# A change to a kernel

A Trainium2 kernel in raw Bass. Each change is traced through the code before it is run; then its result is given, and at the end why.

## The inputs

From the reference program:

~~~python
kernel_name = 'mk_conv_attn_hybrid_d2_conv_nhwc128_a3e8ec'
~~~

The reference program's inputs, by name, type and shape:

~~~text
x: float32 [8, 56, 56, 128]
L0_conv_w_in: float32 [128, 128]
L0_conv_b_in: float32 [128]
L0_conv_dw_w: float32 [128, 1, 3, 3]
L0_conv_dw_b: float32 [128]
L0_conv_bn_g: float32 [128]
L0_conv_bn_b: float32 [128]
L0_conv_bn_m: float32 [128]
L0_conv_bn_v: float32 [128]
L0_conv_w_off: float32 [128, 72]
L0_conv_b_off: float32 [72]
L0_conv_w_msk: float32 [128, 36]
L0_conv_b_msk: float32 [36]
L0_conv_w_out: float32 [128, 128]
L0_conv_b_out: float32 [128]
L0_conv_ln1_g: float32 [128]
L0_conv_ln1_b: float32 [128]
L0_conv_w_fc1: float32 [128, 512]
L0_conv_b_fc1: float32 [512]
L0_conv_w_fc2: float32 [512, 128]
L0_conv_b_fc2: float32 [128]
L0_conv_ln2_g: float32 [128]
L0_conv_ln2_b: float32 [128]
L0_conv_gamma1: float32 [128]
L0_conv_gamma2: float32 [128]
L1_attn_Wq: float32 [128, 128]
L1_attn_Wk: float32 [128, 128]
L1_attn_Wv: float32 [128, 128]
L1_ffn_router_w: float32 [128, 8]
L1_ffn_router_b: float32 [8]
L1_ffn_expert_w: float32 [8, 128, 128]
L1_ffn_expert_b: float32 [8, 128]
~~~

## The kernel

This version passes the check below. Parts that the changes do not touch are left out, as marked.

~~~python
from contextlib import ExitStack
import concourse.bass as bass
from concourse import mybir
F32 = mybir.dt.float32
I32 = mybir.dt.int32
U32 = mybir.dt.uint32
ALU = mybir.AluOpType
ACT = mybir.ActivationFunctionType
AX = mybir.AxisListType
C = 128
IMG = 56
PAD = IMG + 2
TOK = IMG * IMG
ROWS = 8
CH = ROWS * IMG
NJ = IMG // ROWS
TT = 112
NT = CH // TT
G = 4
CG = C // G
P9 = 9
GP = G * P9
CORNERS = 4
POS = IMG + 1
BLK = 7
# ... lines 26 to 31 stand in the diff
PRIMED = 16
RING = 4
HID = 4 * C
NH = HID // C
NE = 8
NEG = -1.0e30
PT_BANKS = (6, 3)
FC1_BANKS = (6, 3)
K_BANK = 6
ROUTE_BANK = 3
WTS_BANK = 2
EXPERT_BANKS = (4, 5, 6)
MAGIC = 1597463007.0
class Steps:
    def __init__(self, eng, sem):
        self.eng, self.sem, self.n = eng, sem, 0
    def did(self, ins):
        ins.then_inc(self.sem, 1)
        self.n += 1
        return ins
    def wait(self):
        self.eng.wait_ge(self.sem, self.n)
    def restart(self):
        self.wait()
        self.eng.sem_clear(self.sem)
        self.n = 0
def per_parity(j):
    return (NJ + 1) // 2 if j % 2 == 0 else NJ // 2
def build(nc, x, w, consts, out):
    N = x.shape[0]
    NTOK = N * TOK
    TILES = NTOK // 128
    SLOTS = TILES // BLK
    PAIR_TILES = 2 * TOK // 128
    PAIRS = N // 2
    assert N % 2 == 0 and PAIRS >= 3 and TILES % RING == 0 and TILES == PAIRS * SLOTS2 * BLK
    table = nc.dram_tensor("column_table", (TABLES * POS * G * PAD, 2 * CG), F32).ap()
    idx_d = nc.dram_tensor("corner_index", (NTOK, GP), U32).ap()
    wts_d = nc.dram_tensor("corner_weight", (NTOK, GP * CORNERS), F32).ap()
    tok_d = nc.dram_tensor("tokens", (NTOK, C), F32).ap()
    ctx = ExitStack()
    def sb(name, shape, dt=F32):
        return ctx.enter_context(nc.sbuf_tensor(name, shape, dt))
    def sem(name):
        return ctx.enter_context(nc.semaphore(name))
    with ctx:
        bank = [ctx.enter_context(nc.psum_tensor(f"bank{i}", [128, 512], F32)) for i in range(8)]
        ident = sb("ident", [128, 128])
        diag = sb("diag", [C, P9, C])
        w_in = sb("w_in", [C, C])
        w_om = sb("w_om", [C, 3 * GP])
        w_out = sb("w_out", [C, C])
        w_fc1 = sb("w_fc1", [C, HID])
        w_fc2 = sb("w_fc2", [C, NH, C])
        b_fc1 = sb("b_fc1", [C, NH])
        wq = sb("wq", [C, C])
        wk = sb("wk", [C, C])
        wv = sb("wv", [C, C])
        w_rt = sb("w_rt", [C, NE])
        w_ex = sb("w_ex", [C, NE, C])
        b_ex = sb("b_ex", [NE, C])
        cols = sb("cols", [C, 5 + P9])
# ... lines 94 to 100 left out
        b_om = sb("b_om", [TT, 3 * GP])
        grid = sb("grid", [TT, 2, NT, GP])
        gidx = sb("gidx", [TT, NT * GP])
        ioff = sb("ioff", [TT, N])
# ... lines 105 to 107 left out
        xpad = sb("xpad", [C, PAD, PAD])
# ... lines 109 to 111 left out
        idx_s = sb("idx_s", [TT, 2, NT * GP], U32)
        wts_s = sb("wts_s", [TT, 2, NT * GP * CORNERS])
        ring = sb("ring", [128, RING, GP * CORNERS, CG])
        x0 = ring[0:TT].rearrange("p r e c -> p (r e c)")[:, 0:NJ * NT * C]\
            .rearrange("p (j t c) -> p j t c", j=NJ, c=C)
        proj0 = ring[0:TT].rearrange("p r e c -> p (r e c)")[:, NJ * NT * C:2 * NJ * NT * C]\
            .rearrange("p (j t c) -> p j t c", j=NJ, c=C)
        idx_r = sb("idx_r", [128, RING, GP], U32)
        wts_r = sb("wts_r", [128, RING, GP * CORNERS])
        y = sb("y", [128, 2, C])
        yT = sb("yT", [128, 128])
        z = sb("z", [128, BLK, C])
        x1 = sb("x1", [128, BLK, C])
        st = sb("st", [128, BLK, 6])
        mv = sb("mv", [128, BLK, 2])
        nwt = sb("nwt", [128, 6, BLK])
        seed = sb("seed", [128, BLK], I32)
        tin = sb("tin", [TT, 2, NT, C])
# ... lines 130 to 147 left out
        o = sb("o", [TT, NT, C])
        arena = sb("arena", [128, 14 * NT * GP + 3 * NT * G + 2 * (NE + 1) * C])
        S = arena[0:TT, 0:NJ * CH].rearrange("p (c n) -> p c n", c=NJ)
        ng = NT * GP
        pos, above, low, frac, my = (
            arena[0:TT, 2 * ng * k:2 * ng * (k + 1)].rearrange("p (a e) -> p a e", a=2) for k in range(5))
        rnd = arena[0:TT, 10 * ng:12 * ng].bitcast(I32).rearrange("p (a e) -> p a e", a=2)
        spot = arena[0:TT, 12 * ng:13 * ng]
        msk = arena[0:TT, 13 * ng:14 * ng]
        mred = arena[0:TT, 14 * ng:14 * ng + 3 * NT * G].rearrange("p (a e) -> p a e", a=3)
        hid = arena[:, 0:NH * 512].rearrange("p (m n) -> p m n", m=NH)
        x1T = arena[:, NH * 512:NH * 512 + BLK * 128]
        gamma = z[:, 0:2, :]
        x1s = arena[:, NH * 512 + BLK * 128:NH * 512 + 2 * BLK * 128].rearrange("p (k c) -> p k c", k=BLK)
        picked = arena[0:TT, 14 * ng + 3 * NT * G:].rearrange("p (b e c) -> p b e c", b=2, c=C)
        wts_p = bank[WTS_BANK][:, 0:GP * CORNERS]
        zeros = v[0:PAD, 0:2, :].rearrange("p g d -> p (g d)")
        cst_in = sem("cst_in")
        border_out = sem("border_out")
        x_in = [sem(f"x_in{i}") for i in range(2)]
# ... lines 168 to 173 stand in the diff
        ident_in = sem("ident_in")
        w_in_in = sem("w_in_in")
        b_in_in = sem("b_in_in")
        cols_in = sem("cols_in")
        w_om_in = sem("w_om_in")
        b_om_in = sem("b_om_in")
        gathered = [sem(f"gathered{i}") for i in range(RING)]
        xb_in = [sem(f"xb_in{i}") for i in range(2)]
        tok_out = [sem(f"tok_out{i}") for i in range(2)]
        tok_in = [sem(f"tok_in{i}") for i in range(2)]
        o_out = sem("o_out")
        zeroed = sem("zeroed")
        pad_zeroed = sem("pad_zeroed")
        consts_made = sem("consts_made")
        f_turned = sem("f_turned")
        f_padded = sem("f_padded")
        f_flat = sem("f_flat")
        f_projected = sem("f_projected")
        f_proj_kept = sem("f_proj_kept")
        f_convolved = sem("f_convolved")
# ... lines 194 to 216 left out
        x2_made = sem("x2_made")
# ... lines 218 to 230 left out
        t1_made = sem("t1_made")
        xm_made = sem("xm_made")
        xm_turned = sem("xm_turned")
        xmT_kept = sem("xmT_kept")
        route_made = sem("route_made")
        route_shifted = sem("route_shifted")
        route_exp = sem("route_exp")
        gate_made = sem("gate_made")
        gate_turned = sem("gate_turned")
        bias_made = sem("bias_made")
        picked_made = sem("picked_made")
        gT_kept = sem("gT_kept")
        experts_made = sem("experts_made")
        experts_read = sem("experts_read")
        o_made = sem("o_made")
        dve_steps = sem("dve_steps")
        dve_passed = sem("dve_passed")
        SC, SH, TMP = 0, 1, 2
        BV, BG, BB, BM, DB, DW = range(6)
        table_v = table.rearrange("(n y g x) (b d) -> n y g x b d", n=TABLES, y=POS, g=G, x=PAD, b=2)
        x_ch = x.rearrange("n (j t r) w c -> n j (r w) t c", j=NJ, t=NT, r=2)
        x_tok = x.rearrange("n h w c -> (n h w) c")
        idx_ch = idx_d.rearrange("(n j t p) e -> n j p t e", n=N, j=NJ, t=NT)
        wts_ch = wts_d.rearrange("(n j t p) e -> n j p t e", n=N, j=NJ, t=NT)
        idx_t = idx_d.rearrange("(t p) e -> t p e", p=128)
        wts_t = wts_d.rearrange("(t p) e -> t p e", p=128)
        x_slot = x_tok.rearrange("(s k p) c -> s p k c", k=BLK, p=128)
        tok_slot = tok_d.rearrange("(s k p) c -> s p k c", k=BLK, p=128)
        tok_pair = tok_d.rearrange("(s h t p) c -> s h p t c", h=2, t=NT, p=TT)
        out_ch = out.rearrange("n h w c -> (n h w) c").rearrange("(n j t p) c -> n j p t c", n=N, j=NJ, t=NT)
        NCONST = [0]
        BORDERS = 4
        def zero_borders(eng, n, count):
            for y0, below in ((0, 0), (POS - 1, 1)):
                eng.dma_start(table_v[n, y0, :, 1:1 + IMG, below].rearrange("g x d -> x g d"),
                              zeros[0:IMG, 0:G * CG].rearrange("p (g d) -> p g d", g=G)).then_inc(count, 16)
            for x_ in (0, PAD - 1):
                eng.dma_start(table_v[n, :, :, x_].rearrange("y g b d -> y g (b d)"),
                              zeros[0:POS, :].rearrange("p (g d) -> p g d", g=G)).then_inc(count, 16)
        STORES = 16 * CORNERS
        def primed(eng, sems):
            for x_ in sems:
                eng.sem_inc(x_, FIRST)
        def units(i, j, q):
            return i * (2 * NJ * (NJ + 1)) + 2 * j * (j + 1) + q * (j + 1)
        def units_below(i, j, q):
            return i * (2 * NJ * (NJ - 1)) + 2 * j * (j - 1) + q * j
# ... lines 278 to 283 stand in the diff
            if isinstance(i, int) and i == 0:
                return []
            return [0, 1] if j == 0 else [j + 1] if j + 1 < NJ else []
        def proj_bank(i, c):
            return (3, 6)[c % 2] if isinstance(i, int) and i == 0 else 3
        def keys(j, c, q):
            return (q + 1) * TT if c == j else CH
        def turned(p, f):
            i, j = 2 * p + f // NJ, f % NJ
            return i * NJ + (min(j + 1, NJ) if j else 0)
        def timeline(eng, first_image, tile, attention, experts_front, mlp):
            def attended(p, a):
                return 2 * p + a // NJ, a % NJ
            def slots(p):
                fixed = isinstance(p, int)
                for n in range(SLOTS2):
                    s = p * SLOTS2 + n
                    fronts = [2 * n + LEAD + h for h in range(2)]
                    live = [not (fixed and f + 2 * NJ * p >= N * NJ) for f in fronts]
                    last = fixed and p == PAIRS - 1 and n == SLOTS2 - 1
                    for h, (k0, k1) in enumerate(PARTS):
# ... lines 305 to 307 left out
                        first, second, third, between = (
                            ((p, n, 1), (p, n, 2), (p, n, 3), (p, n, 4)),
                            ((p, n, 5), None, (p, n, 6), (p, n, BLK)))[h]
                        if last:
                            first, second, third, between = (
                                (None, (p, n, 1), (p, n, 2), None),
                                (None, (p, n, 4), (p, n, 5), None))[h]
                        if att:
                            attention(i, j, h, s, (p, fronts[h]), first, second)
                        else:
                            tile(*first)
# ... lines 319 to 321 left out
                        if last:
                            tile(p, n, k1 - 1)
                        mlp(s, n, h, last, (p, fronts[h] + 1), g + 1 if att else 0, between)
# ... lines 325 to 329 left out
            with eng.Fori(1, PAIRS - 1) as p:
# ... lines 331 to 337 left out
        def _(sp):
# ... lines 339 to 343 left out
            for c in range(2, NJ):
                sp.dma_start(x0[:, c], x_ch[0, c]).then_inc(x0_in[c], 16)
            def load_x(i, c):
                sp.wait_ge(f_turned, FIRST + i * NJ + max(c - 1, 0))
                sp.sem_inc(passed, 1)
                sp.dma_start(xin[:, c % 2], x_ch[i, c]).then_inc(x_in[c % 2], 16)
            def fill_table(i, c):
                source = proj0[:, c] if isinstance(i, int) and i == 0 else proj[:, c % 2]
                sp.wait_ge(f_proj_kept, FIRST + i * NJ + c + 1)
                sp.sem_inc(passed, 1)
                for below in range(2):
                    for half in range(2):
                        y0 = ROWS * c + 1 - below + half * NT
                        sp.dma_start(table_v[i % TABLES, y0:y0 + NT, :, 1:1 + IMG, below]
                                     .rearrange("t g x d -> x (t g) d"),
                                     source[half * IMG:(half + 1) * IMG].rearrange("p t (g d) -> p (t g) d", g=G))\
                            .then_inc(table_out[c % 2], 16)
            def store_corners(i, j):
                sp.wait_ge(f_iw_made, FIRST + i * NJ + j + 1)
                sp.sem_inc(passed, 1)
                sp.dma_start(idx_ch[i, j], idx_s[:, j % 2].rearrange("p (t e) -> p t e", t=NT))\
                    .then_inc(iw_out[j % 2], 16)
                sp.dma_start(wts_ch[i, j], wts_s[:, j % 2].rearrange("p (t e) -> p t e", t=NT))\
                    .then_inc(iw_out[j % 2], 16)
            def first_image():
                for c in range(NJ):
                    if c == NJ - 2:
                        store_corners(0, 0)
                        sp.dma_start(b_out[:, :], w["b_out"].partition_broadcast(128)).then_inc(tok_out[0], 16)
                        sp.dma_start(b_fc2[:, :], w["b_fc2"].partition_broadcast(128)).then_inc(tok_out[1], 16)
                        sp.dma_start(lower[:, :], consts["lower"]).then_inc(o_out, 16)
                    fill_table(0, c)
                sp.wait_ge(iw_out[0], PRIMED + 32)
                for r in range(3):
                    ring_load(0, r)
                for half in range(2):
                    load_residual(0, half)
            def load_residual(s, half):
                k0, k1 = PARTS[half]
                sp.dma_start(x1[:, k0:k1, :], x_slot[s, :, k0:k1]).then_inc(xb_in[half], 16)
            def front(p, f):
                i, j = 2 * p + f // NJ, f % NJ
                i1, fresh = {0: (i, (2, 3)), 1: (i, (4,)), 2: (i, (5,)), 3: (i, (6,)), 5: (i + 1, (0, 1))}\
                    .get(j, (i, ()))
                if not (isinstance(i1, int) and (i1 == 0 or i1 >= N)):
                    for c in fresh:
                        load_x(i1, c)
                for c in turned_in(i, j):
                    fill_table(i, c)
                store_corners(i, j)
                if isinstance(i, int) and i == 0 and j == 1:
                    sp.wait_ge(iw_out[1], PRIMED + 32)
                    ring_load(0, 3)
            def image_ready(i):
                for par in range(2):
                    sp.wait_ge(table_out[par], (i + 1) * (STORES * per_parity(par)))
                    sp.sem_inc(passed, 1)
                    sp.wait_ge(iw_out[par], PRIMED + (i + 1) * (32 * per_parity(par)))
                    sp.sem_inc(passed, 1)
            def ring_load(p, t):
                r = (p * PAIR_TILES + t) % RING
                sp.wait_ge(ring_free, p * PAIR_TILES + t + 1)
                sp.sem_inc(passed, 1)
                if not (isinstance(p, int) and p * PAIR_TILES + t == 0):
                    sp.wait_ge(iw_in, (p * PAIR_TILES + t) * 32)
                    sp.sem_inc(passed, 1)
                sp.dma_start(idx_r[:, bass.ds(r, 1)].rearrange("p o e -> p (o e)"), idx_t[p * PAIR_TILES + t])\
                    .then_inc(iw_in, 16)
                sp.dma_start(wts_r[:, bass.ds(r, 1)].rearrange("p o e -> p (o e)"), wts_t[p * PAIR_TILES + t])\
                    .then_inc(iw_in, 16)
            def tile(p, n, k):
                t = n * BLK + k + RING
                if isinstance(p, int) and p * PAIR_TILES + t >= TILES:
                    return
                if isinstance(p, int) and p * PAIR_TILES + t == RING:
                    image_ready(0)
                    sp.wait_ge(table_zeroed, 16 * BORDERS * (TABLES - 1))
                if t == PAIR_TILES // 2:
                    image_ready(2 * p + 1)
# ... lines 423 to 428 stand in the diff
                if second:
                    tile(*second)
            def mlp(s, n, half, last, fronts, n_att, between):
                k0, k1 = PARTS[half]
                if between:
# ... lines 434 to 448 stand in the diff
                if third:
                    tile(*third)
                if unit:
                    i, j = unit
                    sp.wait_ge(o_made, FIRST + i * NJ + j + 1)
                    sp.sem_inc(passed, 1)
                    sp.dma_start(out_ch[i, j], o[:, :, :]).then_inc(o_out, 16)
            timeline(sp, first_image, tile, attention, experts_front, mlp)
            sp.wait_ge(o_out, PRIMED + 16 * N * NJ)
        @block.gpsimd
        def _(pool):
            def const(dst, src):
                pool.dma_start(dst, src).then_inc(cst_in, 16)
                NCONST[0] += 1
            pool.memset(zeros, 0.0).then_inc(zeroed, 1)
            pool.wait_ge(zeroed, 1)
            pool.dma_start(gidx[:, :], consts["gidx"]).then_inc(gathered[RING - 1], 16)
            zero_borders(pool, 0, border_out)
            with nc.allow_non_contiguous_dma("constants"):
                const(w_out[:, :], w["w_out"])
                const(w_fc1[:, :], w["w_fc1"])
                const(w_fc2[:, :, :], w["w_fc2"].rearrange("(m p) c -> p m c", p=C))
                const(b_fc1[:, :], w["b_fc1"].rearrange("(m p) -> p m", p=C))
                for k, (g_, a_, c_) in enumerate((("gamma1", "ln1_g", "ln1_b"), ("gamma2", "ln2_g", "ln2_b"))):
                    const(gamma[:, k, :], w[g_].partition_broadcast(128))
                    const(ln_a[:, k, :], w[a_].partition_broadcast(128))
                    const(ln_c[:, k, :], w[c_].partition_broadcast(128))
                const(wq[:, :], w["Wq"])
                const(wk[:, :], w["Wk"])
                const(wv[:, :], w["Wv"])
                const(w_rt[:, :], w["router_w"])
                const(w_ex[:, :, :], w["expert_w"].rearrange("e d c -> d e c"))
                const(b_ex[:, :], w["expert_b"])
                const(causal[:, :], consts["causal"])
                const(b_rt[:, :], w["router_b"].partition_broadcast(TT))
            for n in range(1, TABLES):
                zero_borders(pool, n, table_zeroed)
# ... lines 486 to 511 stand in the diff
            primed(act, (f_padded, f_flat, f_hidden, f_mask_exp, yT_kept, x1T_kept, hid_kept, xnT_kept, qkv_kept, s_copied,
                         p_made, pT_kept[0], xmT_kept, route_exp, gT_kept, picked_made, wts_kept))
            with nc.allow_non_contiguous_dma("constants"):
                act.dma_start(cols[:, :], w["cols"]).then_inc(cols_in, 16)
                act.dma_start(w_om[:, :], w["w_om"]).then_inc(w_om_in, 16)
                act.dma_start(b_om[:, :], w["b_om"].partition_broadcast(TT)).then_inc(b_om_in, 16)
                act.dma_start(grid[:, :, :, :], consts["grid"].rearrange("p (a t e) -> p a t e", a=2, t=NT))\
                    .then_inc(iw_out[0], 16)
                act.dma_start(ioff[:, :], consts["ioff"]).then_inc(iw_out[1], 16)
            act.wait_ge(pad_zeroed, 1)
            def tile(p, n, k):
                if follows(k):
                    turned_tile(p * PAIR_TILES + n * BLK + k - 1)
                if isinstance(p, int) and p == 0 and n == 0 and k == 0:
                    keep_weights(p, n, k)
                keep_weights(p, n, k + 1)
            def keep_weights(p, n, k):
                t = p * PAIR_TILES + n * BLK + k
                if isinstance(p, int) and t >= TILES:
                    return
                act.wait_ge(iw_in, t * 32 + 32)
                act.wait_ge(weighted, FIRST + t)
                act.activation(wts_p, wts_r[:, bass.ds(t % RING, 1)].rearrange("p o e -> p (o e)"), ACT.Copy)\
                    .then_inc(wts_kept, 1)
            def turned_tile(t):
                act.wait_ge(y_turned, FIRST + t + 1)
                act.activation(yT[:, :], bank[7][:, 0:128], ACT.Copy).then_inc(yT_kept, 1)
            def mlp(s, n, half, last, fronts, n_att, between):
                k0, k1 = PARTS[half]
                cols_ = (k1 - k0) * 128
                turned_tile(s * BLK + k1 - 1)
                act.wait_ge(x1_turned, FIRST + s * 2 + half + 1)
                act.activation(x1T[:, 0:cols_], bank[half][:, 0:cols_], ACT.Copy).then_inc(x1T_kept, 1)
                act.wait_ge(fc2_made, FIRST + s * 2 + half)
                for c in range(NH):
                    act.wait_ge(fc1_made, FIRST + s * (2 * NH) + half * NH + c + 1)
                    act.activation(hid[:, c, 0:cols_], bank[FC1_BANKS[c % 2]][:, 0:cols_], ACT.Gelu,
                                   bias=b_fc1[:, c:c + 1]).then_inc(hid_kept, 1)
# ... lines 550 to 555 stand in the diff
                act.activation(xnT[:, :], bank[0][:, 0:CH], ACT.Copy).then_inc(xnT_kept, 1)
                act.wait_ge(qkv_made, FIRST + g * 3 + 1)
                act.activation(qT[:, :], bank[1][:, 0:CH], ACT.Copy, scale=float(C) ** -0.5).then_inc(qkv_kept, 1)
                act.wait_ge(qkv_made, FIRST + g * 3 + 2)
                if j == 0:
                    act.wait_ge(pv_made, FIRST + units(i, 0, 0))
                act.activation(kT[:, j], bank[K_BANK][:, 0:CH], ACT.Copy).then_inc(qkv_kept, 1)
                act.wait_ge(qkv_made, FIRST + g * 3 + 3)
                act.activation(v[:, NT * j:NT * (j + 1), :],
                               bank[3][0:TT, :].rearrange("p (t c) -> p t c", t=NT), ACT.Copy)\
                    .then_inc(qkv_kept, 1)
                def keep_scores(q, c):
                    u0 = units(i, j, q)
                    act.wait_ge(s_made, FIRST + u0 + c + 1)
                    act.wait_ge(p_turned, FIRST + (units(i, j, q - 1) + c + 1 if q else u0))
                    act.activation(S[:, c], bank[4 + c % 2][0:TT, 0:CH], ACT.Copy).then_inc(s_copied, 1)
                for c in range(j):
                    keep_scores(0, c)
                if first:
                    tile(*first)
                for q in range(NT):
# ... lines 577 to 579 left out
                    if q >= 2:
                        act.wait_ge(t1_made, FIRST + qg - 1)
# ... lines 582 to 662 left out
        def _(dve):
            step = Steps(dve, dve_steps)
            primed(dve, (f_proj_kept, f_logits_read, f_mask_shifted, f_iw_made, y_made, z_kept, x1_made,
                         m_kept, x2_made, xn_made, s_masked, max_made, pT_kept[1], t1_made, xm_made, route_shifted,
                         gate_made, experts_read, o_made, weighted))
            def rsqrt(val, n, p, eps, scratch):
# ... lines 669 to 675 left out
                for _ in range(3):
# ... lines 677 to 697 left out
            for edge in (0, PAD - 1):
                dve.memset(xpad[:, edge, :], 0.0)
                dve.memset(xpad[:, 1:1 + IMG, edge:edge + 1], 0.0)
            dve.sem_inc(pad_zeroed, 1)
            dve.sem_inc(ring_free, RING)
            def fold_conv():
# ... lines 704 to 715 left out
                dve.sem_inc(consts_made, 1)
            def shift_grid():
                dve.wait_ge(b_om_in, 16)
                for x_ in (iw_out[0], iw_out[1], gathered[RING - 1]):
                    dve.wait_ge(x_, PRIMED)
                for a in range(2):
                    step.did(dve.tensor_tensor(grid[:, a], grid[:, a],
                                               b_om[:, a * GP:(a + 1) * GP].unsqueeze(1).broadcast_to([TT, NT, GP]),
                                               ALU.add))
                step.restart()
                dve.sem_inc(consts_made, 1)
            def late_constants():
                dve.wait_ge(cst_in, 16 * NCONST[0])
                for x_ in (tok_out[0], tok_out[1], o_out):
                    dve.wait_ge(x_, PRIMED)
                step.did(dve.tensor_tensor(ln_a[:, :, :], ln_a[:, :, :], gamma[:, :, :], ALU.mult))
                step.did(dve.tensor_tensor(ln_c[:, :, :], ln_c[:, :, :], gamma[:, :, :], ALU.mult))
                step.restart()
                dve.sem_inc(consts_made, 1)
            def keep_z(s, k):
                t = s * BLK + k
                for half, (k0, k1) in enumerate(PARTS):
                    if k == k0:
                        dve.wait_ge(tok_out[half], PRIMED + s * 16)
                dve.wait_ge(z_made, FIRST + t + 1)
                dve.tensor_tensor(z[:, k, :], bank[7][:, 128:128 + C], b_out[:, :], ALU.add).then_inc(z_kept, 1)
            def multiply(p, n, k):
# ... lines 743 to 748 stand in the diff
                dve.tensor_tensor(
                    corners, corners, wts_p.unsqueeze(2).broadcast_to([128, GP * CORNERS, CG]), ALU.mult)\
                    .then_inc(weighted, 1)
            def sum_up(p, n, k):
                t = p * PAIR_TILES + n * BLK + k
                dve.wait_ge(weighted, FIRST + t + 1)
                dve.sem_inc(dve_passed, 1)
                step.restart()
                dve.tensor_reduce(
                    y[:, k % BLK % 2].rearrange("p (g c) -> p g c", g=G),
                    ring[:, bass.ds(t % RING, 1)].rearrange("p o (g e) c -> p (o g) c e", g=G), AX.X, ALU.add)\
                    .then_inc(y_made, 1)
                if follows(k):
                    keep_z(p * SLOTS2 + n, k - 1)
                dve.wait_ge(y_made, FIRST + t + 1)
                dve.sem_inc(ring_free, 1)
            def tile(p, n, k):
                multiply(p, n, k)
                sum_up(p, n, k)
            def mlp(s, n, half, last, fronts, n_att, between):
                k0, k1 = PARTS[half]
                nk = k1 - k0
                def shifted(k_):
                    return dve.tensor_tensor(x1s[:, k0:k1, :], x1[:, k0:k1, :],
                                             ln_c[:, k_].unsqueeze(1).broadcast_to([128, nk, C]), ALU.add)
                def normed_and_added(dst, k_):
                    for k in range(k0, k1):
                        step.did(dve.bn_stats(st[:, k, :], z[:, k, :]))
                    step.wait()
                    for k in range(k0, k1):
                        step.did(dve.bn_aggr(mv[:, k, :], st[:, k, :]))
                    step.wait()
                    for k in range(k0, k1):
                        step.did(dve.scalar_tensor_tensor(z[:, k, :], z[:, k, :], mv[:, k, 0:1], ln_a[:, k_],
                                                          ALU.subtract, ALU.mult))
                    r = rsqrt(mv[:, k0:k1, 1], nk, 128, 1e-5, nwt)
                    for k in range(k0, k1):
                        ins = dve.scalar_tensor_tensor(dst[:, k, :], z[:, k, :], r[:, k - k0:k - k0 + 1], x1s[:, k, :],
                                                       ALU.mult, ALU.add)
                        if k < k1 - 1:
# ... lines 789 to 792 left out
                keep_z(s, k1 - 1)
                dve.wait_ge(z_kept, FIRST + s * BLK + k1)
# ... lines 795 to 800 left out
                dve.tensor_tensor(z[:, k0:k1, :],
# ... lines 802 to 805 left out
                normed_and_added(z, 1).then_inc(x2_made, 1)
                step.restart()
            def attention(i, j, h, s, fronts, first, second):
                g = i * NJ + j
                buf = 1 - h
                if first:
                    multiply(*first)
                dve.wait_ge(tok_in[buf], (s + h) * 16)
                dve.wait_ge(xm_turned, FIRST + g)
                layer_norm(tin[:, buf], xn, NT, TT, 1e-5).then_inc(xn_made, 1)
                if first:
                    sum_up(*first)
# ... lines 818 to 839 left out
                for q in range(NT):
# ... lines 841 to 859 left out
                    dve.scalar_tensor_tensor(t1[:, q, :], bank[1][0:TT, 0:C], rinv[:, 1:2], tin[:, buf, q, :],
                                             ALU.mult, ALU.add).then_inc(t1_made, 1)
# ... lines 862 to 866 left out
            def keep_projected(i, c):
                dve.wait_ge(f_projected, FIRST + i * NJ + c + 1)
                target = proj[:, c % 2]
                if isinstance(i, int) and i == 0:
                    target = proj0[:, c]
                else:
                    dve.wait_ge(table_out[c % 2], (i * per_parity(c) + c // 2) * STORES)
# ... lines 874 to 887 left out
            def front_positions(i, j):
# ... lines 889 to 891 left out
                for a in range(2):
                    step.did(dve.tensor_tensor(pos[:, a].rearrange("p (t e) -> p t e", t=NT),
                                               lt[:, :, a * GP:(a + 1) * GP], grid[:, a], ALU.add))
                dve.tensor_tensor(msk.rearrange("p (t e) -> p t e", t=NT), lt[:, :, 2 * GP:3 * GP],
                                  b_om[:, 2 * GP:].unsqueeze(1).broadcast_to([TT, NT, GP]), ALU.add)\
                    .then_inc(f_logits_read, 1)
                step.wait()
                dve.wait_ge(f_logits_read, FIRST + i * NJ + j + 1)
                step.did(dve.tensor_reduce(mred[:, 0], by_group, AX.X, ALU.max))
                step.did(dve.tensor_scalar(pos[:, 1], pos[:, 1], float(ROWS * j), None, ALU.add))
                step.wait()
                dve.tensor_tensor(by_group, by_group, mred[:, 0].unsqueeze(2).broadcast_to([TT, NT * G, P9]),
                                  ALU.subtract).then_inc(f_mask_shifted, 1)
                step.did(dve.tensor_scalar(pos, pos, 0.0, float(IMG + 1), ALU.max, ALU.min))
                step.wait()
                step.did(dve.tensor_copy(rnd, pos))
                step.wait()
                step.did(dve.tensor_tensor(above, rnd, pos, ALU.is_gt))
                step.wait()
                step.did(dve.tensor_tensor(low, rnd, above, ALU.subtract))
                step.wait()
                step.did(dve.tensor_scalar(low, low, float(IMG), None, ALU.min))
                step.wait()
                step.did(dve.tensor_tensor(frac, pos, low, ALU.subtract))
                step.did(dve.scalar_tensor_tensor(spot, low[:, 1], float(G * PAD), low[:, 0], ALU.mult, ALU.add))
                step.wait()
                step.did(dve.scalar_tensor_tensor(spot, spot, 1.0, gidx[:, :], ALU.mult, ALU.add))
                step.wait()
                dve.wait_ge(iw_out[j % 2], PRIMED + (i * per_parity(j) + j // 2) * 32)
                step.did(dve.tensor_scalar(idx_s[:, j % 2], spot, ioff[:, bass.ds(i, 1)], None, ALU.add))
            def front_weights(i, j):
                by_group = msk.rearrange("p (g e) -> p g e", e=P9)
                dve.wait_ge(f_mask_exp, FIRST + i * NJ + j + 1)
                step.did(dve.tensor_reduce(mred[:, 1], by_group, AX.X, ALU.add))
                step.wait()
                step.did(dve.reciprocal(mred[:, 2], mred[:, 1]))
                step.wait()
                step.did(dve.tensor_tensor(by_group, by_group,
                                           mred[:, 2].unsqueeze(2).broadcast_to([TT, NT * G, P9]), ALU.mult))
                step.wait()
                step.did(dve.tensor_tensor(my[:, 1], msk, frac[:, 1], ALU.mult))
                step.wait()
                step.did(dve.tensor_tensor(my[:, 0], msk, my[:, 1], ALU.subtract))
                step.wait()
                corner = wts_s[:, j % 2].rearrange("p (e x y) -> p y x e", y=2, x=2)
                for dy in range(2):
                    step.did(dve.tensor_tensor(corner[:, dy, 1], my[:, dy], frac[:, 0], ALU.mult))
                step.wait()
                for dy in range(2):
                    step.did(dve.tensor_tensor(corner[:, dy, 0], my[:, dy], corner[:, dy, 1], ALU.subtract))
                step.restart()
                dve.sem_inc(f_iw_made, 1)
# ... lines 944 to 981 left out
            def add_experts(g):
                dve.wait_ge(o_out, PRIMED + g * 16)
# ... lines 984 to 992 left out
                dve.sem_inc(o_made, 1)
            def experts_front(unit, ahead, third, s, n_att):
                if unit:
                    i, j = unit
                    g = i * NJ + j
                    dve.wait_ge(t1_made, FIRST + g * NT + NT)
# ... lines 999 to 1020 left out
        def _(pe):
# ... lines 1022 to 1024 left out
            def banks_left(fronts, n_mlp, n_att):
                p, f = fronts
                if isinstance(p, int) and 2 * NJ * p + f > N * NJ:
# ... lines 1028 to 1032 left out
            def tile(p, n, k):
                if follows(k):
                    project(p * PAIR_TILES + n * BLK + k - 1, k - 1)
# ... lines 1036 to 1041 left out
            def mlp(s, n, half, last, fronts, n_att, between):
                k0, k1 = PARTS[half]
                cols_ = (k1 - k0) * 128
                project(s * BLK + k1 - 1, k1 - 1)
                banks_left(fronts, s * 2 + half, n_att)
                pe.wait_ge(x1_made, FIRST + s * 2 + half + 1)
                for k in range(k0, k1):
                    ins = pe.transpose(bank[half][:, (k - k0) * 128:(k - k0 + 1) * 128], x1[:, k, :], ident[:, :])
# ... lines 1050 to 1056 left out
                for k in range(k0, k1):
                    for c in range(NH):
                        ins = pe.matmul(bank[4 + half][:, (k - k0) * C:(k - k0 + 1) * C],
                                        hid[:, c, (k - k0) * 128:(k - k0 + 1) * 128], w_fc2[:, c, :],
                                        start=(c == 0), stop=(c == NH - 1))
                ins.then_inc(fc2_made, 1)
            def attention(i, j, h, s, fronts, first, second):
# ... lines 1064 to 1095 left out
                if first:
                    tile(*first)
                for q in range(NT):
# ... lines 1099 to 1101 left out
                    for c in range(j + 1):
# ... lines 1103 to 1107 left out
                        if c == 0:
                            pe.wait_ge(t1_made, FIRST + g * NT + q)
# ... lines 1110 to 1116 left out
            def turn_x(i, c):
                if isinstance(i, int) and i == 0:
                    source = x0[:, c]
                    pe.wait_ge(x0_in[c], 16)
                else:
                    source = xin[:, c % 2]
                    pe.wait_ge(x_in[c % 2], ((i - 1) * per_parity(c) + c // 2) * 16 + 16)
                pe.wait_ge(f_flat, FIRST + i * NJ + c)
                for t in range(NT):
                    ins = pe.transpose(bank[1][:, t * TT:(t + 1) * TT], source[:, t, :], ident[0:TT, 0:TT])
                ins.then_inc(f_turned, 1)
            def project_x(i, c):
                pe.wait_ge(f_flat, FIRST + i * NJ + c + 1)
                first = isinstance(i, int) and i == 0
                pe.wait_ge(f_proj_kept, FIRST + i * NJ + (max(c - 1, 0) if first else c))
# ... lines 1132 to 1159 left out
            def find_logits(fi, fj):
                pe.wait_ge(f_hidden, FIRST + fi * NJ + fj + 1)
                for t in range(NT):
                    ins = pe.matmul(bank[0][0:TT, t * C:t * C + 3 * GP], hT[:, fj % 2, t * TT:(t + 1) * TT],
                                    w_om[:, :], start=True, stop=True)
                ins.then_inc(f_logits, 1)
            def experts_front(unit, ahead, third, s, n_att):
# ... lines 1167 to 1170 left out
                if unit:
                    i, j = unit
                    g = i * NJ + j
                    pe.wait_ge(t1_made, FIRST + g * NT + NT)
                if ahead:
# ... lines 1176 to 1178 left out
                    if isinstance(fi, int) and fi == 0:
# ... lines 1180 to 1238 left out
def shape_constants(n_images):
    import numpy as np
    p = np.arange(TT)
    e = np.arange(GP)
    grid = np.zeros((TT, 2, NT, GP), np.float32)
    grid[:, 0] = (p % IMG)[:, None, None] + (e % P9 // 3)[None, None, :]
    grid[:, 1] = (p // IMG)[:, None, None] + 2 * np.arange(NT)[None, :, None] + (e % P9 % 3)[None, None, :]
    gidx = np.tile((e // P9 * PAD).astype(np.float32), (TT, NT))
    ioff = np.tile((np.arange(n_images) % TABLES * POS * G * PAD).astype(np.float32), (TT, 1))
# ... lines 1248 to 1251 left out
def kernel(**inputs):
# ... lines 1253 to 1261 left out
    arrays["cols"] = np.concatenate(columns + [taken["dw_w"].reshape(C, P9)], axis=1)
    arrays["w_om"] = np.concatenate([taken["w_off"][:, 0::2], taken["w_off"][:, 1::2], taken["w_msk"]], axis=1)
# ... lines 1264 to 1266 left out
    aps = {k: nc.dram_tensor("in_" + k, a.shape, mybir.dt.from_np(a.dtype), kind="ExternalInput").ap()
           for k, a in given.items()}
    out = nc.dram_tensor("out_0", arrays["x"].shape, F32, kind="ExternalOutput").ap()
# ... lines 1270 to 1272 left out
~~~

## The check

Each version is built for the chip and then run in the instruction-level simulator with its race detector on. The run must end, and the outputs must be finite and agree with the reference within bounds. A version can fail by a data race, a semaphore race, a deadlock, NaN or inf, wrong values, a read of memory that it has not written, or a refusal by the build. The simulator fills memory that was never written with NaN and refuses most reads of bytes that still belong to an earlier tile.

## Change 1, to the kernel above

~~~diff
--- before.py
+++ after.py
@@ -26,6 +26,9 @@
 SLOTS2 = 7
 CONV_AFTER = 2
 PARTS = ((0, 4), (4, BLK))
+FETCHED = (1, 3, 5)
+TURNS = 3
+LOADS = 16
 TABLES = 3
 LEAD = 8
 FIRST = 1
@@ -168,6 +171,7 @@
         table_out = [sem(f"table_out{i}") for i in range(2)]
         iw_out = [sem(f"iw_out{i}") for i in range(2)]
         iw_in = sem("iw_in")
+        fetched = {(k, i): sem(f"fetched{k}_{i}") for k in FETCHED for i in range(TURNS)}
         passed = sem("passed")
         table_zeroed = sem("table_zeroed")
         x0_in = [sem(f"x0_in{j}") for j in range(NJ)]
@@ -278,6 +282,13 @@
         def units_of(par, i, j, q):
             n = [(jj + 2 - par) // 2 for jj in range(NJ)]
             return i * (NT * sum(n)) + NT * sum(n[:j]) + q * n[j]
+        def is_fetched(p, t):
+            return t % BLK in FETCHED and not (isinstance(p, int) and p * PAIR_TILES + t < RING)
+        def fetched_by(p, t):
+            p, n, k = p + t // PAIR_TILES, t % PAIR_TILES // BLK, t % BLK
+            i = n % TURNS
+            before = (k < RING and i == 0)
+            return fetched[k, i], p * len(range(i, SLOTS2, TURNS)) + n // TURNS + 1 - before
         def follows(k):
             return k % BLK not in (k0 for k0, _ in PARTS)
         def turned_in(i, j):
@@ -423,6 +434,21 @@
                 if t == PAIR_TILES:
                     image_ready(2 * p + 2)
                 ring_load(p, t)
+                if is_fetched(p, t):
+                    fetch_last(p, t)
+            def fetch_last(p, t):
+                tile_ = p * PAIR_TILES + t
+                done, _ = fetched_by(p, t)
+                for p0 in range(0, 128, LOADS):
+                    _, rows = nc.values_load_multi_w_load_instructions(
+                        idx_t[tile_, p0:p0 + LOADS, GP - 1:GP].rearrange("p e -> e p"),
+                        engines=[mybir.EngineType.SP], min_val=0, max_val=TABLES * POS * G * PAD - 2,
+                        skip_runtime_bounds_check_because="positions are clamped to the padded image")
+                    for k, row in enumerate(rows):
+                        sp.dma_start(ring[p0 + k:p0 + k + 1, bass.ds(tile_ % RING, 1), (GP - 1) * CORNERS:, :]
+                                     .rearrange("p o e c -> p (o e c)"),
+                                     table[bass.ds(row, 2)].rearrange("(o r) d -> o (r d)", o=1))\
+                            .then_inc(done, 16)
             def attention(i, j, h, s, fronts, first, second):
                 if first:
                     tile(*first)
@@ -434,15 +460,8 @@
                     tile(*between)
                 sp.wait_ge(x2_made, FIRST + 2 * s + half + 1)
                 sp.sem_inc(passed, 1)
-                sp.dma_start(tok_slot[s, :, k0:k1], z[:, k0:k1, :]).then_inc(tok_out[half], 16)
                 if not last:
                     load_residual(s + 1, half)
-                sp.wait_ge(tok_out[half], PRIMED + s * 16 + 16)
-                sp.sem_inc(passed, 1)
-                if not (isinstance(s, int) and s == 0):
-                    sp.wait_ge(t1_made, FIRST + s * (2 * NT) + NT * (half - 1))
-                    sp.sem_inc(passed, 1)
-                sp.dma_start(tin[:, half], tok_pair[s, half]).then_inc(tok_in[half], 16)
             def experts_front(unit, ahead, third, s, n_att):
                 if ahead:
                     front(*ahead)
@@ -486,26 +505,41 @@
             pool.wait_ge(border_out, 16 * BORDERS)
             for par in range(2):
                 pool.wait_ge(table_out[par], STORES * per_parity(par))
-            def fill_ring(q, source):
-                for r in range(RING):
-                    pool.wait_ge(iw_in, q * (RING * 32) + (r + 1) * 32)
+            GROUP = RING * BLK
+            count = [[0] * GROUP, [0] * GROUP]
+            for first in range(2):
+                for u in range(GROUP):
+                    n = GP - is_fetched(1 - first, u)
+                    count[first][u] = n + (count[first][u - RING] if u >= RING else 0)
+            def gathers(q, u):
+                if u < 0:
+                    q, u = q - 1, u + GROUP
+                if isinstance(q, int) and q < 1:
+                    return 0 if q < 0 else count[1][u]
+                last = GROUP - RING + u % RING
+                return count[1][last] + (q - 1) * count[0][last] + count[0][u]
+            def fill_ring(q):
+                for u in range(GROUP):
+                    t, r = q * GROUP + u, u % RING
+                    tables = TABLES
+                    if isinstance(q, int):
+                        tables = next(n for n in range(1, TABLES + 1) if n == TABLES or (t + 1) * 128 <= n * TOK)
+                    pool.wait_ge(iw_in, t * 32 + 32)
                     pool.sem_inc(tile_begun, 1)
-                    for e in range(GP):
+                    for e in range(GP - (is_fetched(0, t) if isinstance(q, int) else is_fetched(1, u))):
                         pool.indirect_dma_start(
                             ring[:, r, e * CORNERS:(e + 1) * CORNERS, :].rearrange("p s c -> p (s c)"), None,
-                            source, bass.IndirectOffsetOnAxis(ap=idx_r[:, r, e:e + 1], axis=0),
+                            table[0:tables * POS * G * PAD], bass.IndirectOffsetOnAxis(ap=idx_r[:, r, e:e + 1], axis=0),
                         ).then_inc(gathered[r], 16)
                         if e == 5:
-                            if r:
-                                pool.wait_ge(gathered[r - 1], q * (16 * GP) + 16 * GP)
-                            else:
-                                pool.wait_ge(gathered[RING - 1], q * (16 * GP) + PRIMED)
+                            last = (r - 1) % RING
+                            pool.wait_ge(gathered[last], gathers(q, u - 1) * 16 + (PRIMED if last == RING - 1 else 0))
                             pool.sem_inc(tile_ready, 1)
-            ends = [(n + 1) * TOK // 128 // RING for n in range(TABLES - 1)] + [TILES // RING]
-            for n in range(TABLES):
-                with pool.Fori(ends[n - 1] if n else 0, ends[n]) as q:
-                    fill_ring(q, table[0:(n + 1) * POS * G * PAD])
-            pool.wait_ge(gathered[RING - 1], 16 * GP * (TILES // RING) + PRIMED)
+            fill_ring(0)
+            fill_ring(1)
+            with pool.Fori(2, TILES // GROUP) as q:
+                fill_ring(q)
+            pool.wait_ge(gathered[RING - 1], 16 * gathers(TILES // GROUP, -1) + PRIMED)
             pool.sem_inc(tile_ready, 1)
         @block.scalar
         def _(act):
@@ -550,6 +584,12 @@
                 if between:
                     p, _, k = between
                     keep_weights(p, n, k + 1)
+                act.wait_ge(x2_made, FIRST + 2 * s + half + 1)
+                act.dma_start(tok_slot[s, :, k0:k1], z[:, k0:k1, :]).then_inc(tok_out[half], 16)
+                act.wait_ge(tok_out[half], PRIMED + s * 16 + 16)
+                if not (isinstance(s, int) and s == 0):
+                    act.wait_ge(t1_made, FIRST + s * (2 * NT) + NT * (half - 1))
+                act.dma_start(tin[:, half], tok_pair[s, half]).then_inc(tok_in[half], 16)
             def attention(i, j, h, s, fronts, first, second):
                 g = i * NJ + j
                 act.wait_ge(xn_turned, FIRST + g + 1)
@@ -743,6 +783,9 @@
                 t = p * PAIR_TILES + n * BLK + k
                 r = t % RING
                 dve.wait_ge(tile_ready, t + 2)
+                if is_fetched(p, n * BLK + k):
+                    done, times = fetched_by(p, n * BLK + k)
+                    dve.wait_ge(done, times * (128 * 16))
                 dve.wait_ge(y_turned, FIRST + t - (1 if k % BLK else 0))
                 dve.wait_ge(wts_kept, FIRST + t + 1)
                 corners = ring[:, bass.ds(r, 1)].rearrange("p o e c -> p (o e) c")
~~~

### Trace

1. Hunks, in order.
 - Constants `FETCHED`, `TURNS`, `LOADS`.
 - Nine semaphores `fetched[k, i]`.
 - Helpers `is_fetched` and `fetched_by`.
 - SP `tile` gains `fetch_last`: register loads from `idx_t`, 128 one-row DMAs from `table` into `ring[..., 140:144, :]`.
 - SP `mlp` loses the `tok_slot` store, the `tok_out` and `t1_made` waits and the `tin` load.
 - Pool: three loops over groups of 4 tiles become groups of 28, with 35 gathers on fetched tiles and new `gathered` counts.
 - ACT `mlp` gains the store and load that SP lost.
 - DVE `multiply` waits on `fetched`.

2. Sizes. PAIR_TILES = 49, SLOTS2 = 7, TILES = 49·PAIRS. `TILES % RING == 0` forces PAIRS to be a multiple of 4, so TILES is a multiple of 196 = 7·28 and `TILES // GROUP` drops nothing. 28 is divisible by RING and by BLK, so `u % RING` equals t % RING and `u % BLK` equals t % BLK.

3. Do Pool, SP and DVE agree on which tiles are fetched? SP starts at t = RING and tests `p * PAIR_TILES + t < RING`. DVE tests the same global tile, excluding tiles 1 and 3. Pool uses `is_fetched(0, t)` for q = 0 and 1, which also excludes 1 and 3, and `is_fetched(1, u)` afterwards. Because 49 % 7 = 0, SP's t up to 52 or more keeps its residue in the next pair. The `between` tile with k = 7 has residue 0 on DVE; the same call on SP, which adds RING, has residue 4, and neither is in `FETCHED`. They agree.

4. Target of `fetched_by`. i = 0 serves n = 0, 3, 6 (three per pair); i = 1 serves 1, 4; i = 2 serves 2, 5. For k = 1, i = 0, p = 0: n = 3 gives 0+1+1-1 = 1, n = 6 gives 2; p = 1, n = 0 gives 3+0+1-1 = 3. These are the first, second and third fetches on that semaphore. For k = 5, n = 0, p = 0: 1, and tile 5 really is fetched. For i = 1, p = 1, n = 4: 2+1+1 = 4, correct. SP at p = 0, t = 50 turns into p = 1, n = 0, k = 1, the same semaphore.

5. Can two fetches on one semaphore be in flight? The closest reuse is n = 6 to n = 0 of the next pair, 7 tiles apart. `ring_load` waits `ring_free` ≥ t+1; with RING added at the start this means tile t-4 is summed, so tile t-7 was already waited for in full by DVE. Each DMA contributes 16, and 128 of them make `times * (128 * 16)`. The Trainium skill's DMA page says only the full increment means landed data; the full count is what DVE waits for. No mixing.

6. Pool counts. `count[1]` is group 0 and `count[0]` any later group, each accumulated per ring slot. `gathers(1, -1)` becomes q = 0, u = 27: `count[1][27]`. At q = 2, u = -1: `count[1][27] + 0·count[0][27] + count[0][27]`, two groups, correct. `gathers(0, -1)` is 0, plus PRIMED for slot 3's `gidx` load. The final wait with q = 7 gives group 0 plus six later groups, for seven groups. At e == 5 of tile t the wait concerns tile t-1 only, whose slot has no later gather issued. `tile_ready` still gets one increment per tile plus the last, matching DVE's `t + 2`.

7. Source bounds. t = 23 gives 24·128 = 3072 ≤ 3136, one table; t = 24 gives two; t = 48 gives 6272 ≤ 6272, two; t = 49 gives three. The old code used three tables from tile 48 on. Highest index: 56·232 + 56 + 174 + 2·13224 = 39670, exactly `max_val`, and `ds(row, 2)` ends at 39672, the table's size.

8. Shapes of the fetch. Source `[2, 64]` becomes `[1, 128]`; destination is one partition, one slot, 4·32 = 128 elements. Both fp32, no cast, so SP may issue it. Gather e = 35 covered exactly corners 140:144, and Pool skips only that one.

9. Who writes what the fetch reads? `idx_d` rows come from `store_corners`; `image_ready(0)` at t = 4, `image_ready(2p+1)` at t = 24 and `image_ready(2p+2)` at t = 49 precede `ring_load` and `fetch_last`. Tile 24 is the first to cross token 3136. Table interiors are covered by the `table_out` waits in the same function, and borders of tables 1 and 2 by `table_zeroed`. Is table 0's border ordered with SP, which never waits `border_out`? Pool waits it before any gather, DVE waits Pool's `tile_ready`, and SP's `ring_free` ≥ 5 needs DVE's tile 0. Closed through that chain.

10. Overwrites. The fetch into slot t % 4 follows `ring_free` for tile t-4, which DVE increments after `y_made`. `x0` and `proj0` alias the ring, but `image_ready(0)` covers the table fills that read `proj0`, and projection had consumed `x0`. Table reuse after three images follows DVE's `f_proj_kept`, long after DVE's `fetched` wait for the old image. Reads of bytes from another tile are not found.

11. ACT's token path. `x2_made` precedes the `z` store, and `tok_out[half]` ≥ 16 + 16s + 16 precedes the load. The load of half 1 needs tokens 448..511, stored by half 0, whose completion ACT awaited earlier. DVE's `keep_z` waits `tok_out` before overwriting `z`. For `tin[0]` the last reader is unit 2s-2, giving 1 + 4(2s-1) = 8s-3, equal to FIRST + 8s - 4. For `tin[1]` it is unit 2s-1, giving 8s+1, equal to FIRST + 8s. The priming of `tok_out` by SP is awaited in `late_constants` before DVE can produce x2.

12. Can ACT block itself? x2 needs `fc2_made`, which needs the `hid_kept` increments that stand before the new wait. The `between` tile on DVE needs weights kept before, and `keep_weights(k+1)` also comes before. k = 4 and 7 need no `turned_tile` since `follows` is false. The printed x2 computation is DVE work only. The t1 targets belong to units already passed. No cycle in the printed lines; some DVE and PE lines of `mlp` are left out.

13. SP without its waits: `load_residual` still follows `x2_made`, the same guard on `x1` as before. SP's other operations have their own waits. DVE's `tok_in` waits meet ACT's increments in the same order.

14. Builder questions. Each fetched tile loads eight batches of 16 registers from a strided DRAM column, unrolled 21 times in the body of the loop over pairs. Whether registers are returned between batches cannot be read from the printed lines, and the Trainium skill does not say. SP puts `sem_inc(passed, 1)` after waits in loops and ACT's new waits do not; ACT's existing code already stacks waits before an instruction, and nobody printed waits on `passed`. Nine more semaphores remain small against the 256 on the core, of which some are reserved.

15. Weighing: counts, bounds and both moved buffers close. The riskiest new access is the one-row DMA into the ring, closed by `ring_free` before it and `dve.wait_ge(done, times * (128 * 16))` after it. What remains is builder behaviour around register loads. The forecast is a pass.

Verdict before the run: it passes the check (chance of passing: 75 in 100).

### Result

The version was refused by the build.

~~~text
ValueError: InstTensorLoad fills several registers from bytes 92300 to 94463 of DRAM tensor corner_index, which cross a 4 KiB boundary of the tensor. On the device that boundary may fall on a 16 MiB-aligned address, and the registers that one load fills from there on do not get the tensor's data (they may get all ones or 0 instead). Use one load on each side of the boundary, or copy the data to SBUF first.
~~~

## Trying a fix

The message says one InstTensorLoad fills several registers across a 4 KiB boundary of `corner_index`. The line is `idx_t[tile_, p0:p0 + LOADS, GP - 1:GP]` in `fetch_last`, added by the change. A row is GP·4 = 144 bytes. Tile 5, the first fetched, starts at row 640; its last column is at 92160 + 140 = 92300, and sixteen rows end at 92300 + 15·144 + 3 = 94463, across 23·4096 = 94208. A tile is 18432 bytes, 4.5 boundaries, so odd tiles start 2048 bytes past one, and in the loop the parity depends on `p`. Batches must therefore split at every 2048 bytes of the tile, which serves both parities. With element 144·r + 140, the cuts fall at rows 14, 28, 42, 56, 71, 85, 99 and 113. This needs no new buffer or semaphore, unlike a copy to SBUF.

~~~diff
--- before.py
+++ after.py
@@ -29,5 +29,5 @@
 FETCHED = (1, 3, 5)
 TURNS = 3
-LOADS = 16
+LOADS = (0, 14, 28, 42, 56, 71, 85, 99, 113, 128)
 TABLES = 3
 LEAD = 8
@@ -440,7 +440,7 @@
                 tile_ = p * PAIR_TILES + t
                 done, _ = fetched_by(p, t)
-                for p0 in range(0, 128, LOADS):
+                for p0, p1 in zip(LOADS, LOADS[1:]):
                     _, rows = nc.values_load_multi_w_load_instructions(
-                        idx_t[tile_, p0:p0 + LOADS, GP - 1:GP].rearrange("p e -> e p"),
+                        idx_t[tile_, p0:p1, GP - 1:GP].rearrange("p e -> e p"),
                         engines=[mybir.EngineType.SP], min_val=0, max_val=TABLES * POS * G * PAD - 2,
                         skip_runtime_bounds_check_because="positions are clamped to the padded image")
~~~

Each load now stays inside one 2048-byte piece of the tensor for either tile parity, so none crosses a 4 KiB boundary. The nine batches hold 14 or 15 rows and still cover rows 0 to 127 once, so each fetch still issues 128 DMAs and the `fetched` targets stand. What remains is builder behaviour with a tile number held in a register, register supply, and any fault that the refusal hid. A pass is more likely than not. Chance of passing: 72 in 100.

The patched version passed the check.

The run confirms that the nine batches of 14 or 15 rows build and pass; the patched version was not run on a chip. The patch cures the fault for the check and gives up only the uniform batches: nine register loads per fetched tile in place of eight. "Batches must therefore split at every 2048 bytes" holds only if one column of `idx_t` is loaded in batches; one value per load, or a dense copy of the column, could also do.

## Why change 1 failed

The rule that decides the case comes from the message: one load that fills several registers may not cross a 4 KiB boundary of the DRAM tensor. Before the change SP only copied `idx_t` into `idx_r` by DMA in `ring_load`, and the gathers took their offsets from there, so the printed lines held no register load from `corner_index` to which the rule could apply.

On a chip. The build refuses this version, so no program exists and nothing reaches a chip.

The trace in hindsight. Step 14 went wrong. It reached the right instruction, "eight batches of 16 registers from a strided DRAM column", but asked only whether registers are returned between batches and never formed the byte range of a batch. Step 15 then named the one-row DMA into the ring as the riskiest new access, left the register loads as "builder behaviour" and forecast a pass.

Step 7 checked the bounds of the loaded values against the table, and step 9 checked who writes `idx_d`. Neither checked the address span of the register load. The shape `(NTOK, GP)`, the dtype U32 and `LOADS = 16` give a span of 15·144 + 4 = 2164 bytes, more than half of 4 KiB. The limit itself is stated by the message, so this sum alone would have raised a question about the load, not settled it.

The recounted numbers of steps 4 to 7 and 11 hold. The trace named no second fault, and the patched version showed none in the check.

To carry over. When a change loads several registers with one instruction from DRAM, compute the first and last byte of each load from the row pitch and check that no 4 KiB boundary of the tensor lies between them. A strided column is the case to suspect. Cut its batches at the boundaries, for every start offset that a loop variable can give, or load one value at a time, or copy the data to SBUF first, or load from a dense, aligned copy whose batch size in bytes divides 4096.
